# A change to a kernel

A Trainium2 kernel in raw Bass. Each change is traced through the code before it is run; then its result is given, and at the end why.

## The inputs

From the reference program:

~~~python
kernel_name = 'mk_conv_seq_d4_conv_nhwc256_ffa9a0'
~~~

The reference program's inputs, by name, type and shape:

~~~text
x: float32 [2, 64, 64, 256]
L0_conv_Wq: float32 [256, 256]
L0_conv_Wk: float32 [256, 256]
L0_conv_Wv1: float32 [256, 256]
L0_conv_Wv2: float32 [256, 256]
L0_conv_Wo: float32 [256, 256]
L0_conv_ln_agg_g: float32 [256]
L0_conv_ln_agg_b: float32 [256]
L0_conv_W1: float32 [256, 512]
L0_conv_b1: float32 [512]
L0_conv_W2: float32 [512, 256]
L0_conv_b2: float32 [256]
L0_conv_ln_out_g: float32 [256]
L0_conv_ln_out_b: float32 [256]
L1_conv_ln_gamma: float32 [256]
L1_conv_ln_beta: float32 [256]
L1_conv_w_q: float32 [256, 256]
L1_conv_b_q: float32 [256]
L1_conv_w_k: float32 [256, 256]
L1_conv_b_k: float32 [256]
L1_conv_w_v: float32 [256, 256]
L1_conv_b_v: float32 [256]
L1_conv_w_p: float32 [256, 256]
L1_conv_b_p: float32 [256]
L2_conv_Wq: float32 [256, 256]
L2_conv_Wk: float32 [256, 256]
L2_conv_Wv1: float32 [256, 256]
L2_conv_Wv2: float32 [256, 256]
L2_conv_Wo: float32 [256, 256]
L2_conv_ln_agg_g: float32 [256]
L2_conv_ln_agg_b: float32 [256]
L2_conv_W1: float32 [256, 512]
L2_conv_b1: float32 [512]
L2_conv_W2: float32 [512, 256]
L2_conv_b2: float32 [256]
L2_conv_ln_out_g: float32 [256]
L2_conv_ln_out_b: float32 [256]
L3_conv_kernel: float32 [3, 3, 256]
~~~

## The kernel

This version passes the check below. Parts that the changes do not touch are left out, as marked.

~~~python
from contextlib import ExitStack
import numpy as np
import concourse.bass as bass
from concourse import mybir
F32 = mybir.dt.float32
F32R = mybir.dt.float32r
ALU = mybir.AluOpType
ACT = mybir.ActivationFunctionType
AX_X = mybir.AxisListType.X
AX_XY = mybir.AxisListType.XY
P = 128
B, N, E, H = 2, 64, 256, 8
D = E // H
# ... lines 14 to 16 left out
R = P // D
# ... lines 18 to 26 left out
TOK = N * N
# ... lines 28 to 45 left out
CREDIT = 96
def after(step, per=1, nth=None):
    return step.number * per + (per if nth is None else nth) + CREDIT
def slot_after(step, dmas=1):
    return (step.pair + 1) * (16 * dmas) + CREDIT
def credit(nc, sems):
    with nc.Block() as block:
        @block.gpsimd
        def _(pool):
            for sem in sems:
                pool.sem_inc(sem, CREDIT)
# ... lines 57 to 59 left out
        def _(pool):
            for sem in sems:
                pool.sem_clear(sem)
def settle(eng, sem):
    eng.sem_inc(sem, 1)
def inverse_root(eng, lib, variance, root, to, tmp, sem, step):
    lib.reciprocal(to, root).then_inc(sem, 1)
    eng.wait_ge(sem, after(step, 5, 1))
    lib.tensor_tensor(tmp, to, to, ALU.mult).then_inc(sem, 1)
    eng.wait_ge(sem, after(step, 5, 2))
    lib.tensor_tensor(tmp, tmp, variance, ALU.mult).then_inc(sem, 1)
    eng.wait_ge(sem, after(step, 5, 3))
    lib.tensor_scalar(tmp, tmp, -0.5, 1.5, ALU.mult, ALU.add).then_inc(sem, 1)
    eng.wait_ge(sem, after(step, 5, 4))
    lib.tensor_tensor(to, to, tmp, ALU.mult).then_inc(sem, 1)
    eng.wait_ge(sem, after(step, 5))
def high_part(lib, to, of):
    return lib.tensor_copy(to, of)
def triangle_layer(nc, consts, x, w, out, name):
    with ExitStack() as ctx:
# ... lines 80 to 83 left out
        psum = ctx.enter_context(nc.psum_tensor(f"{name}_psum", [P, 8, BANK], F32))
# ... lines 85 to 91 left out
        scores = sb("scores", [P, R * N, N])
        scores_i = scores[:, :, :].rearrange("p (r i) l -> p r i l", r=R)
        neg_max = sb("neg_max", [P, R * N])[:, :]
        neg_max_i = neg_max.rearrange("p (r i) -> p r i", r=R)
        work = sb("work", [P, 15744])
        at = [0]
        def part(n):
            at[0] += n
            assert at[0] <= 15744
            return work[:, at[0] - n:at[0]]
        x_row = [part(2 * E).rearrange("p (t c) -> p t c", t=2) for _ in range(2)]
        x_col = [part(2 * E).rearrange("p (t c) -> p t c", t=2) for _ in range(2)]
# ... lines 104 to 112 stand in the diff
        v1_diag = part(E * 32)
        prod_d = [part(CU * N) for _ in range(2)]
        prod_p = [part(CU * N) for _ in range(2)]
        a_sb = [part(HPOOL * N) for _ in range(2)]
        probs = part(2 * R * N)
        x_pair, x_res, x_pairT, hn, hT, on = (part(E) for _ in range(6))
        o_sb = part(REGIONS * P).rearrange("p (k i j) -> p k i j", k=REGIONS, i=2)
        reluT = part(F)
# ... lines 121 to 131 left out
        with nc.Block() as block:
            @block.sync
            def _(sp):
                for dst, src in ((wv1, w["Wv1"]), (w1, w["W1"]), (w2, w["W2"])):
                    sp.dma_start(dst[:, :, :], src.rearrange("(k p) n -> p k n", p=P)).then_inc(weights_in, 16)
                wo_rows = w["Wo"].rearrange("(k q g) n -> g q k n", k=REGIONS, g=4)
                for g in range(4):
                    for i in range(2):
                        rows = slice(32 * g + 16 * i, 32 * g + 16 * i + 16)
                        sp.dma_start(wo[rows, :, :], wo_rows[g]).then_inc(weights_in, 16)
                for dst, src in ((agg_g, w["ln_agg_g"]), (agg_b, w["ln_agg_b"]), (b1, w["b1"]), (b2, w["b2"])):
                    sp.dma_start(dst[:, :], src.rearrange("(k p) -> p k", p=P), allow_slow_non_contiguous=True).then_inc(weights_in, 16)
                for dst, src in ((out_g, w["ln_out_g"]), (out_b, w["ln_out_b"])):
                    sp.dma_start(dst[:, :], src.rearrange("(a n) -> a n", a=1).to_broadcast([P, E])).then_inc(weights_in, 16)
            @block.tensor
            def _(pe):
                pe.wait_ge(weights_in, 16 * WEIGHTS)
                for f in range(FC):
                    for k in range(KC):
                        mm = nc.tensor.matmul(psum[:, 0, f:f + 1], w1[:, k, f * P:f * P + P], b2[:, k:k + 1],
                                              start=(k == 0), stop=(k == KC - 1))
                mm.then_inc(b1_mm, 1)
            @block.vector
            def _(dve):
                for i in range(2):
                    ins = nc.vector.tensor_reduce(row_mask[:, i:i + 1],
                                                  eye.rearrange("p (g i q) -> p i g q", g=4, i=2)[:, i], AX_XY, ALU.add)
                ins.then_inc(mask_made, 1)
                dve.wait_ge(b1_mm, 1)
                nc.vector.tensor_tensor(b1[:, :], b1[:, :], psum[:, 0, 0:FC], ALU.subtract).then_inc(b1_made, 1)
                nc.vector.tensor_tensor(agg_b[:, :], agg_b[:, :], b2[:, :], ALU.add).then_inc(b_made, 1)
# ... lines 163 to 170 stand in the diff
                 "probs_ready", "a_mm", "a_copy", "d_ready", "p_ready", "unit_mm",
                 "o_copy", "wo_mm", "h0_ready", "stats1", "mean1", "stats2",
                 "mean2", "root", "rstd", "hn_ready", "hT_mm", "hT_copy", "w1_mm",
                 "relu_ready", "w2_mm", "on_ready", "scaled", "out_ready", "out_stored",
                 "settled", "sp_settled")
        s = {k: sem(k) for k in names}
        credit(nc, s.values())
        rows_in, cols_in = (s["rows_in0"], s["rows_in1"]), (s["cols_in0"], s["cols_in1"])
        with nc.Fori(0, B) as b:
            def group_steps(eng, body):
                half = b * (GROUPS // 2)
                body(Step(half, -1), None)
                for g in range(2):
                    body(Step(half, g), (0, g))
                with eng.Fori(0, GROUPS // 2 - 2) as i:
                    for u in range(2):
                        body(Step(half + i, 2 + u), (i, 2 + u))
                for g in (GROUPS - 2, GROUPS - 1):
# ... lines 189 to 196 stand in the diff
                        sp.wait_ge(s["xT_mm"], after(g - 2))
                        for t in range(2):
                            sp.dma_start(x_row[g.slot][:, t, :],
                                         x_toks[bass.ds(b, 1), bass.ds(i * 2 + t, 1)].rearrange("a s p c -> p (a s c)")
                                         ).then_inc(rows_in[g.slot], 16)
                            for j in range(2):
                                sp.dma_start(x_col[g.slot][N * j:N * j + N, t, :],
                                             x_cols[bass.ds(b, 1), bass.ds(i * 2 + t, 1), j].rearrange("a s r c -> r (a s c)")
                                             ).then_inc(cols_in[g.slot], 16)
                    half = b * (GROUPS // 2)
                    load(Step(half, 0), 0)
                    for dst, src in ((wq, w["Wq"]), (wk, w["Wk"]), (wv2, w["Wv2"])):
                        sp.dma_start(dst, src.rearrange("(k p) n -> p k n", p=P)).then_inc(s["qkv_in"], 16)
                    load(Step(half, 1), 1)
                    with sp.Fori(0, GROUPS // 2 - 1) as i:
                        for u in range(2):
# ... lines 213 to 221 stand in the diff
                        nxt = g + 1
                        if where is None or g.odd < GROUPS - 1:
                            pe.wait_ge(rows_in[nxt.slot], slot_after(nxt, 2))
                            pe.wait_ge(cols_in[nxt.slot], slot_after(nxt, 4))
                            pe.wait_ge(s["rowT_copy"], after(nxt - 1))
                            pe.wait_ge(s["colT_copy"], after(nxt - 1))
                            for bank, src in ((t_bank[0], x_row[nxt.slot]), (t_bank[1], x_col[nxt.slot])):
                                for k in range(KC):
                                    for t in range(2):
                                        c = (k * 2 + t) * P
                                        mm = nc.tensor.transpose(psum[:, bank, c:c + P], src[:, t, k * P:k * P + P], eye)
                            mm.then_inc(s["xT_mm"], 1)
                        if where is not None:
                            pe.wait_ge(s["v2_copy"], after(g - 1))
                            for a in range(2):
                                for k in range(KC):
                                    mm = nc.tensor.matmul(v2_psum[:, a, :], colT[g.slot][:, k, a * P:(a + 1) * P],
                                                          wv2[:, k, :], start=(k == 0), stop=(k == KC - 1))
                            mm.then_inc(s["v2_mm"], 1)
                        if where is None or g.odd < GROUPS - 1:
                            if where is None:
                                pe.wait_ge(s["qkv_in"], (b + 1) * 48 + CREDIT)
# ... lines 244 to 251 stand in the diff
                                    for k in range(KC):
                                        mm = nc.tensor.matmul(psum[:, bank, t * 2 * P:(t + 1) * 2 * P],
                                                              wt[:, k, t * P:t * P + P], src[:, k],
                                                              start=(k == 0), stop=(k == KC - 1))
# ... lines 256 to 270 stand in the diff
                def _(act):
                    def body(g, where):
                        nxt = g + 1
                        if where is None or g.odd < GROUPS - 1:
                            act.wait_ge(s["xT_mm"], after(nxt))
                            act.wait_ge(s["qk_mm"], after(nxt - 1))
                            nc.scalar.activation(rowT[:, :, :], psum[:, t_bank[0], :].rearrange("p (k n) -> p k n", k=KC),
                                                 ACT.Copy).then_inc(s["rowT_copy"], 1)
                        if where is not None:
                            i, u = where
                            act.wait_ge(s["v2_mm"], after(g))
                            for odd in range(2):
                                of = v2_psum[N * odd:N * odd + N, :, :]
                                for twice in range(2):
                                    rows = slice(N * twice, N * twice + N)
                                    to = v2[rows, :, bass.ds((i * 2 + u) * 4, 4)].rearrange("p n (a b) -> p b n a", b=2)[:, odd]
                                    ins = nc.scalar.activation(to, of.rearrange("p a n -> p n a"), ACT.Copy)
                            ins.then_inc(s["v2_copy"], 1)
                        if where is None or g.odd < GROUPS - 1:
                            act.wait_ge(s["qk_mm"], after(nxt))
                            act.wait_ge(s["scores_mm"], after(nxt - 2))
# ... lines 292 to 312 stand in the diff
                    def body(g, where):
                        nxt = g + 1
                        if where is None or g.odd < GROUPS - 1:
                            dve.wait_ge(s["xT_mm"], after(nxt))
                            dve.wait_ge(s["v2_mm"], after(nxt - 2))
                            nc.vector.tensor_copy(colT[nxt.slot], psum[:, t_bank[1], :].rearrange("p (k n) -> p k n", k=KC)
                                                  ).then_inc(s["colT_copy"], 1)
                        if where is not None and where[1] > 0:
# ... lines 321 to 335 stand in the diff
                        nc.vector.tensor_reduce(group_max, scores[:, :, bass.ds((i * 2 + u) * 4, 4)], AX_X, ALU.max
                                                ).then_inc(s["group_max"], 1)
                        dve.wait_ge(s["group_max"], after(g))
                        nc.vector.tensor_tensor(neg_max, neg_max, group_max, ALU.max).then_inc(s["maxima"], 1)
                    def after_maxima(g):
                        return g.number + 2 * b + 2 + CREDIT
                    nc.vector.memset(neg_max, float(np.finfo(np.float32).min)).then_inc(s["maxima"], 1)
                    group_steps(dve, body)
# ... lines 344 to 346 left out
                    nc.vector.tensor_scalar(neg_max, neg_max, -1.0 / float(np.sqrt(D)), None, ALU.mult
# ... lines 348 to 351 left out
            ND, NPL = len(ORDINAL["D"]), len(ORDINAL["P"])
            LOW = P
            LAST_LOW = ORDINAL["D"][LOW // CU - 1]
            A, OW, T, V, Y, X, Z = (0, 1), 2, 3, 4, 5, 6, 7
# ... lines 356 to 360 left out
            def first_channel(u):
                e = UNITS[u]
                return (0 if e == "D" else HD * D) + ORDINAL[e].index(u) * CU
            def pair_steps(eng, body):
# ... lines 365 to 370 left out
                with eng.Fori(0, HALF - 2) as i:
# ... lines 372 to 375 left out
            def single_steps(eng, body):
# ... lines 377 to 382 left out
                with eng.Fori(2, PAIRS - 2) as n:
# ... lines 384 to 386 left out
            def after_root(n, nth=5, per=5):
                return (n.number + b - 1) * per + nth + CREDIT
# ... lines 389 to 395 left out
            with nc.Block() as block:
                @block.sync
                def _(sp):
                    def load_pair(m, i):
                        sp.wait_ge(s["pairT_mm"], after(m - 1))
                        sp.dma_start(x_pair, x_toks[bass.ds(b, 1), bass.ds(i, 1)].rearrange("a s p c -> p (a s c)")
                                     ).then_inc(s["pair_in"], 16)
                    def load_res(m, i):
                        sp.wait_ge(s["h0_ready"], after(m - 1))
                        sp.dma_start(x_res, x_toks[bass.ds(b, 1), bass.ds(i, 1)].rearrange("a s p c -> p (a s c)")
                                     ).then_inc(s["res_in"], 16)
                    def store(m, i):
                        sp.wait_ge(s["out_ready"], after(m))
                        sp.dma_start(out_toks[bass.ds(b, 1), bass.ds(i, 1)].rearrange("a s p c -> p (a s c)"),
# ... lines 410 to 428 left out
                def _(pe):
                    def unit(n, u):
                        if UNITS[u] == "D":
                            k = ORDINAL["D"].index(u)
# ... lines 433 to 451 left out
                    def body(n, prep, units, dense, last, i):
# ... lines 453 to 488 left out
                        if prep:
                            pe.wait_ge(s["probs_ready"], after(nxt))
                            a_bank = psum[:, T, :].rearrange("p (t r j) -> p t r j", t=2, r=R)
                            for r in range(R):
# ... lines 493 to 520 left out
                def _(act):
                    def body(n, prep, units, dense, last, i):
                        nxt, prv, old = n + 1, n - 1, n - 2
                        if last:
                            act.wait_ge(s["w1_mm"], after(old))
                            act.wait_ge(s["w2_mm"], after(old - 1))
                            for f in range(FC):
                                ins = nc.scalar.activation(reluT[:, f * P:f * P + P], psum[:, Z, f * P:f * P + P],
                                                           ACT.Relu, bias=b1[:, f:f + 1])
                            ins.then_inc(s["relu_ready"], 1)
                        if prep:
                            act.wait_ge(s["a_copy"], after(nxt - 1))
                            for c in range(2 * R):
                                r, ii = divmod(c, 2)
                                ins = nc.scalar.activation(
                                    psum[:, T, c * N:c * N + N],
                                    scores_i[:, r, bass.ds((i + 1) * 2 + ii, 1), :].rearrange("p a l -> p (a l)"),
                                    ACT.Exp, bias=neg_max_i[:, r, bass.ds((i + 1) * 2 + ii, 1)], scale=1.0 / float(np.sqrt(D)),
                                    accum_out=sums[nxt.slot][:, c:c + 1])
                            ins.then_inc(s["exp_ready"], 1)
# ... lines 541 to 546 left out
                        if prep:
                            act.wait_ge(s["pairT_mm"], after(nxt))
                            act.wait_ge(s["v1_mm"], after(nxt - 1))
                            nc.scalar.activation(x_pairT, psum[:, V, 0:E], ACT.Copy).then_inc(s["pairT_copy"], 1)
# ... lines 551 to 555 left out
                        if prep:
# ... lines 557 to 559 left out
                            nc.scalar.activation(a_sb[nxt.slot], psum[:, T, HD * N:H * N], ACT.Copy)
                            nc.scalar.activation(psum[:, A[nxt.slot], 0:HD * N], psum[:, T, 0:HD * N], ACT.Copy
# ... lines 562 to 567 left out
                        if dense:
                            act.wait_ge(s["hT_mm"], after(prv))
                            act.wait_ge(s["w2_mm"], after(prv - 1))
                            for k in range(KC):
                                ins = nc.scalar.activation(hT[:, k * P:k * P + P], psum[:, Y, k * P:k * P + P], ACT.Identity,
                                                           bias=agg_b[:, k:k + 1], scale=agg_g[:, k:k + 1])
                            ins.then_inc(s["hT_copy"], 1)
                        if prep:
                            act.wait_ge(s["v1_mm"], after(nxt))
                            act.wait_ge(s["v1_diag_zero"], b + 1 + CREDIT)
                            act.wait_ge(s["unit_mm"], after(nxt - 1, NU, LAST_LOW + 1))
                            put_v1(0).then_inc(s["v1_low"], 1)
                        if units:
                            act.wait_ge(s["unit_mm"], after(n, NU))
                            act.wait_ge(s["wo_mm"], after(n - 1))
                            for ii in range(2):
                                ins = nc.scalar.activation(o_sb[:, :, ii, :],
                                                           psum[:, OW, 0:E].rearrange("p (k j) -> p k j", k=REGIONS),
                                                           ACT.Copy, scale=row_mask[:, ii:ii + 1])
                            ins.then_inc(s["o_copy"], 1)
# ... lines 588 to 590 left out
                    def put_v1(upper):
                        for ii in range(2):
                            rows = slice(N * ii, N * ii + N)
                            first = v1_diag[rows, LOW * 32 * upper + 16 * ii:]
                            to = bass.AP(first.tensor, first.offset,
                                         [list(first.ap[0]), [64 * 32, 2], [4 * 32 + 1, 16], [32, 4]])
                            ins = nc.scalar.activation(to, psum[rows, V, E + LOW * upper:E + LOW * upper + LOW].rearrange(
                                "p (k q g) -> p k q g", k=2, g=4), ACT.Copy)
                        return ins
                    pair_steps(act, body)
                @block.vector
                def _(dve):
                    def unit(n, k):
# ... lines 604 to 606 left out
                        dve.wait_ge(s["unit_mm"], product_free(n, k, "D"))
                        nc.vector.tensor_tensor(prod_d[k % 2].rearrange("p (d j) -> p d j", d=CU), v2[:, c:c + CU, :],
                                                psum[:, A[n.slot], (c // D) * N:(c // D + 1) * N].unsqueeze(1).to_broadcast([P, CU, N]),
                                                ALU.mult).then_inc(s["d_ready"], 1)
                    def body(n, prep, units, dense, last, i):
                        nxt, prv, old = n + 1, n - 1, n - 2
                        if isinstance(i, int) and i == -1:
                            nc.vector.memset(psum[:, X, E:E + 8], 1.0).then_inc(s["small_set"], 1)
                            nc.vector.memset(eps, EPS_TRI).then_inc(s["small_set"], 1)
                            dve.wait_ge(s["small_set"], b * 2 + 2 + CREDIT)
# ... lines 617 to 627 left out
                        if prep:
# ... lines 629 to 632 left out
                            nc.vector.tensor_tensor(probs.rearrange("p (c l) -> p c l", c=2 * R),
                                                    psum[:, T, :].rearrange("p (c l) -> p c l", c=2 * R),
                                                    inv.unsqueeze(2).to_broadcast([P, 2 * R, N]), ALU.mult
# ... lines 636 to 671 left out
                def _(pool):
                    def unit(n, k):
                        c = HD * D + k * CU
                        h = c // D - HD
# ... lines 676 to 696 left out
def global_layer(nc, consts, x, w, xn_dram, q_dram, out):
# ... lines 698 to 701 left out
    with ExitStack() as ctx:
# ... lines 703 to 706 left out
        psum = ctx.enter_context(nc.psum_tensor("global_psum", [P, 8, BANK], F32))
# ... lines 708 to 718 left out
        def part(n):
            at[0] += n
            return work[:, at[0] - n:at[0]]
        x_in = [part(T4 * E).rearrange("p (t c) -> p t c", t=T4) for _ in range(2)]
        centred = part(T4 * E).rearrange("p (t c) -> p t c", t=T4)
        xn = [part(T4 * E).rearrange("p (t c) -> p t c", t=T4) for _ in range(2)]
        xnT = part(KC * BANK).rearrange("p (k n) -> p k n", k=KC)
        qT_out = [part(KC * BANK).rearrange("p (k n) -> p k n", k=KC) for _ in range(2)]
        k_sum = part(KC * BANK).rearrange("p (k n) -> p k n", k=KC)
        v_sum = part(T4 * E).rearrange("p (t c) -> p t c", t=T4)
        stats, mv = part(T4 * 6), part(T4 * 2)
        rstd, root, tmp, variance = (part(T4) for _ in range(4))
        at[0] = 0
        rows = [part(TOK) for _ in range(2)]
        qT = [part(KC * P).rearrange("p (k n) -> p k n", k=KC) for _ in range(2)]
        xn_in = [part(E) for _ in range(2)]
        xn_bp = [part(E) for _ in range(2)]
        y = [part(E) for _ in range(2)]
        maxima, row_max = part(CHUNK), part(1)
        neg_max = [part(1) for _ in range(2)]
        EXPS = 4
        sums, total = [part(EXPS) for _ in range(2)], part(1)
        inv = [part(1) for _ in range(2)]
# ... lines 742 to 750 left out
            def _(sp):
                n = 0
                for dst, src in ((wq, w["w_q"]), (wk, w["w_k"]), (wv, w["w_v"]), (wp, w["w_p"])):
                    sp.dma_start(dst[:, :, :], src.rearrange("(k p) n -> p k n", p=P)).then_inc(weights_in, 16)
                    n += 1
                for dst, src in ((bq, w["b_q"]), (bk, w["b_k"]), (bv, w["b_v"])):
                    sp.dma_start(dst[:, :], src.rearrange("(k p) -> p k", p=P), allow_slow_non_contiguous=True).then_inc(weights_in, 16)
                    n += 1
                for dst, src in ((gamma, w["ln_gamma"]), (beta, w["ln_beta"]), (bp, w["b_p"])):
                    sp.dma_start(dst[:, :], src.rearrange("(a n) -> a n", a=1).to_broadcast([P, E])).then_inc(weights_in, 16)
                    n += 1
                sp.wait_ge(weights_in, 16 * n)
            WEIGHTS = 10
            @block.tensor
            def _(pe):
                pe.wait_ge(weights_in, 16 * WEIGHTS)
                for k in range(KC):
                    for m in range(KC):
                        mm = nc.tensor.transpose(psum[:, 0, (m * KC + k) * P:(m * KC + k + 1) * P], wv[:, k, m * P:m * P + P], eye)
                mm.then_inc(wvT_mm, 1)
                pe.wait_ge(wvT_copy, 1)
                for k in range(KC):
                    for m in range(KC):
                        nc.tensor.matmul(psum[:, 1, k * E:(k + 1) * E], wvT[:, m, k * P:k * P + P], wp[:, m, :],
                                         start=(m == 0), stop=(m == KC - 1))
                pe.wait_ge(bv_wide, 1)
                for m in range(KC):
                    mm = nc.tensor.matmul(psum[:, 2, 0:E], bv_rows[:, m, 0:P], wp[:, m, :],
                                          start=(m == 0), stop=(m == KC - 1))
                mm.then_inc(fold_mm, 1)
            @block.vector
            def _(dve):
                dve.wait_ge(weights_in, 16 * WEIGHTS)
                nc.vector.tensor_copy(bv_rows[:, :, 0:P], bv[:, :].unsqueeze(2).to_broadcast([P, KC, P])).then_inc(bv_wide, 1)
                dve.wait_ge(wvT_mm, 1)
                nc.vector.tensor_copy(wvT[:, :, 0:E], psum[:, 0, :].rearrange("p (m c) -> p m c", m=KC)).then_inc(wvT_copy, 1)
                dve.wait_ge(fold_mm, 1)
                nc.vector.tensor_copy(wv[:, :, :], psum[:, 1, :].rearrange("p (k n) -> p k n", k=KC)).then_inc(fold_copy, 1)
                nc.vector.tensor_tensor(bp[:, :], bp[:, :], psum[:, 2, 0:E], ALU.add).then_inc(bp_total, 1)
                dve.wait_ge(fold_copy, 1)
                dve.wait_ge(bp_total, 1)
        names = ("x_in0", "x_in1", "xn_out0", "xn_out1", "q_out0", "q_out1", "stats", "mean", "variance", "root", "rstd",
                 "centred", "scaled", "xn_ready", "xT_mm", "xT_copy", "qk_mm", "v_mm", "q_copy", "k_sum", "k_high", "k_low", "v_sum", "v_high", "v_low",
                 "qT_in0", "qT_in1", "res_in0", "res_in1", "res_ready", "scores_mm", "scores_copy",
# ... lines 795 to 801 left out
        with nc.Fori(0, B) as b:
            def group_steps(eng, body):
                half = b * (G // 2)
                body(Step(half, -1), None, True, False)
                with eng.Fori(0, G // 2 - 1) as i:
# ... lines 807 to 810 left out
            with nc.Block() as block:
                @block.sync
                def _(sp):
                    def load(g, i):
                        sp.wait_ge(s["centred"], after(g - 2, T4))
                        sp.dma_start(x_in[g.slot], toks[bass.ds(b, 1), bass.ds(i, 1)].rearrange("a g (t p) c -> p (a g t) c", p=P)
                                     ).then_inc(x_loaded[g.slot], 16)
                    def store(g, i):
                        sp.wait_ge(s["xn_ready"], after(g))
                        sp.dma_start(xn_toks[bass.ds(b, 1), bass.ds(i, 1)].rearrange("a g (t p) c -> p (a g t) c", p=P),
                                     xn[g.slot]).then_inc(xn_stored[g.slot], 16)
                        sp.wait_ge(s["q_copy"], after(g, KC))
                        for k in range(KC):
                            sp.dma_start(q_dram[bass.ds(b, 1), k, :, bass.ds(i * BANK, BANK)].rearrange("a p n -> p (a n)"),
# ... lines 825 to 840 left out
                def _(dve):
                    def norm(g):
                        dve.wait_ge(x_loaded[g.slot], slot_after(g))
                        dve.wait_ge(s["centred"], after(g - 1, T4))
                        for t in range(T4):
                            ins = nc.vector.bn_stats(stats[:, 6 * t:6 * t + 6], x_in[g.slot][:, t, :])
                        ins.then_inc(s["stats"], 1)
                        dve.wait_ge(s["stats"], after(g))
                        settle(dve, s["settled"])
                        for t in range(T4):
                            ins = nc.vector.bn_aggr(mv[:, 2 * t:2 * t + 2], stats[:, 6 * t:6 * t + 6])
                        ins.then_inc(s["mean"], 1)
# ... lines 853 to 861 left out
                    def body(g, i, ahead, now):
                        if ahead:
                            norm(g + 1)
                        if now:
                            keys, tiles = bass.ds(i * BANK, BANK), bass.ds(i * T4, T4)
# ... lines 867 to 876 left out
                def _(pool):
                    def body(g, i, low):
                        pool.wait_ge(s["centred"], after(g, T4))
                        pool.wait_ge(xn_stored[(g - 2).slot], slot_after(g - 2))
                        pool.wait_ge(s["xT_mm"], after(g - 1))
# ... lines 882 to 888 left out
                    def split(g, i):
                        pool.wait_ge(s["k_high"], after(g))
                        keys, tiles = bass.ds(i * BANK, BANK), bass.ds(i * T4, T4)
# ... lines 892 to 904 left out
                def _(pe):
                    def body(g, i, ahead, now):
                        if now:
                            pe.wait_ge(s["xT_copy"], after(g, KC))
                            pe.wait_ge(s["q_copy"], after(g - 1, KC))
# ... lines 910 to 915 left out
                            mm.then_inc(s["qk_mm"], 1)
# ... lines 917 to 924 left out
                        if ahead:
# ... lines 926 to 930 left out
                            mm.then_inc(s["xT_mm"], 1)
                    group_steps(pe, body)
                @block.scalar
                def _(act):
                    def body(g, i, ahead, now):
                        if now:
                            act.wait_ge(s["xT_mm"], after(g))
                            act.wait_ge(s["v_mm"], after(g - 1))
                            for k in range(KC):
                                nc.scalar.activation(xnT[:, k, :], psum[:, k, :], ACT.Copy).then_inc(s["xT_copy"], 1)
                        if ahead:
                            act.wait_ge(s["variance"], after(g + 1))
                            nc.scalar.activation(root, variance, ACT.Sqrt).then_inc(s["root"], 1)
                        if now:
                            act.wait_ge(s["qk_mm"], after(g))
                            act.wait_ge(q_stored[(g - 2).slot], slot_after(g - 2, KC))
                            for k in range(KC):
                                nc.scalar.activation(qT_out[g.slot][:, k, :], psum[:, 2 + k, :], ACT.Identity,
                                                     bias=bq[:, k:k + 1]).then_inc(s["q_copy"], 1)
                            act.wait_ge(s["k_low"], after(g - 1))
                            for k in range(KC):
                                nc.scalar.activation(k_sum[:, k, :], psum[:, 4 + k, :], ACT.Identity,
                                                     bias=bk[:, k:k + 1]).then_inc(s["k_sum"], 1)
                    group_steps(act, body)
# ... lines 955 to 957 left out
            def tile_steps(eng, body):
# ... lines 959 to 961 left out
                with eng.Fori(0, HALF - 2) as i:
# ... lines 963 to 968 left out
            with nc.Block() as block:
                @block.sync
                def _(sp):
                    def load(m, i):
                        sp.wait_ge(s["q_low"], after(m - 2))
                        sp.dma_start(qT[m.slot], q_dram[bass.ds(b, 1), :, :, bass.ds(i * P, P)].rearrange("a k p n -> p (a k) n")
                                     ).then_inc(qT_loaded[m.slot], 16)
                    def load_res(m, i):
                        sp.wait_ge(s["res_ready"], after(m - 2))
                        sp.dma_start(xn_in[m.slot], xn_tiles[bass.ds(b, 1), bass.ds(i, 1)].rearrange("a s p c -> p (a s c)")
                                     ).then_inc(res_loaded[m.slot], 16)
                    def store(m, i):
                        sp.wait_ge(s["y_ready"], after(m))
                        sp.dma_start(out_tiles[bass.ds(b, 1), bass.ds(i, 1)].rearrange("a s p c -> p (a s c)"),
# ... lines 983 to 1003 left out
                def _(pe):
                    def body(n, scores, probs, dense, i):
                        nxt, prv = n + 1, n - 1
                        def run(what, c):
                            if what == "S" and scores:
                                if c == 0:
                                    pe.wait_ge(s["q_low"], after(nxt))
                                if c >= 2:
                                    pe.wait_ge(s["scores_copy"], after(nxt, CHUNK, c - 1))
                                else:
                                    pe.wait_ge(s["scores_copy"], after(nxt - 1, CHUNK, CHUNK + c - 1))
                                keys = slice(c * BANK, (c + 1) * BANK)
# ... lines 1016 to 1019 left out
                                mm.then_inc(s["scores_mm"], 1)
                            if what == "T" and probs:
# ... lines 1022 to 1026 left out
                                for t in range(T4):
                                    mm = nc.tensor.transpose(psum[:, TB[c % 2], t * P:t * P + P],
                                                             rows[n.slot][:, c * BANK + t * P:c * BANK + (t + 1) * P], eye)
# ... lines 1030 to 1045 left out
                def _(act):
                    def body(n, scores, probs, dense, i):
                        nxt, prv = n + 1, n - 1
                        for c in range(CHUNK):
                            if scores:
                                act.wait_ge(s["scores_mm"], after(nxt, CHUNK, c + 1))
                                if c == 0:
                                    act.wait_ge(s["pT_mm"], after(nxt - 2, CHUNK))
                                nc.scalar.activation(rows[nxt.slot][:, c * BANK:(c + 1) * BANK], psum[:, SB[c % 2], :],
                                                     ACT.Copy).then_inc(s["scores_copy"], 1)
                        if scores:
                            act.wait_ge(s["neg_max"], after(nxt))
                            for e in range(EXPS):
                                part_ = rows[nxt.slot][:, e * (TOK // EXPS):(e + 1) * (TOK // EXPS)]
                                nc.scalar.activation(part_, part_, ACT.Exp, bias=neg_max[nxt.slot], scale=scale,
                                                     accum_out=sums[nxt.slot][:, e:e + 1]).then_inc(s["exp_ready"], 1)
                    tile_steps(act, body)
                @block.vector
                def _(dve):
                    def split_q(m):
                        dve.wait_ge(qT_loaded[m.slot], slot_after(m))
                        dve.wait_ge(s["scores_mm"], after(m - 2, CHUNK))
                        high_part(nc.vector, q_high[:, m.slot], qT[m.slot]).then_inc(s["q_high"], 1)
                        dve.wait_ge(s["q_high"], after(m))
                        nc.vector.tensor_tensor(q_low[:, m.slot], qT[m.slot], q_high[:, m.slot].bitcast(F32), ALU.subtract
                                                ).then_inc(s["q_low"], 1)
                    def body(n, scores, probs, dense, i):
# ... lines 1073 to 1084 left out
                        for at_, op in enumerate(ORDER):
                            what, c = op[0], int(op[1:])
                            if what == "S" and scores:
                                dve.wait_ge(s["scores_copy"], after(nxt, CHUNK, c + 1))
                                nc.vector.tensor_reduce(maxima[:, c:c + 1], rows[nxt.slot][:, c * BANK:(c + 1) * BANK],
# ... lines 1090 to 1115 left out
                def _(pool):
                    with pool.Fori(0, HALF) as i:
                        for u in range(2):
                            m = Step(b * HALF + i, u)
                            pool.wait_ge(res_loaded[m.slot], slot_after(m))
                            pool.wait_ge(s["y_ready"], after(m - 1 - u))
                            nc.gpsimd.tensor_tensor(xn_bp[m.slot], xn_in[m.slot], bp[:, :], ALU.add
                                                    ).then_inc(s["res_ready"], 1)
        clear(nc, [weights_in, wvT_mm, wvT_copy, bv_wide, fold_mm, fold_copy, bp_total, *s.values()])
def conv_layer(nc, consts, x, taps, out):
    G = N // 8
    NP = N + 2
    with ExitStack() as ctx:
# ... lines 1129 to 1132 left out
        psum = ctx.enter_context(nc.psum_tensor("conv_psum", [P, 8, BANK], F32))
# ... lines 1134 to 1141 left out
        names = ("taps_in", "cleared", "x_in0", "x_in1", "xT_mm", "image_copy", "summed", "products", "back_mm", "back_copy", "out0", "out1", "sp_settled")
# ... lines 1143 to 1147 left out
        with nc.Block() as block:
            @block.sync
            def _(sp):
                for k in range(KC):
                    sp.dma_start(tap[:, k, :], taps.rearrange("a b (k p) -> k p (a b)", p=P)[k], allow_slow_non_contiguous=True).then_inc(s["taps_in"], 16)
                sp.wait_ge(s["taps_in"], 16 * KC + CREDIT)
            @block.gpsimd
            def _(pool):
                nc.gpsimd.memset(image[:, 0, :], 0.0).then_inc(s["cleared"], 1)
            @block.vector
            def _(dve):
                nc.vector.memset(image[:, 1, :], 0.0).then_inc(s["cleared"], 1)
                dve.wait_ge(s["cleared"], 2 + CREDIT)
# ... lines 1161 to 1164 left out
        with nc.Fori(0, B) as b:
            half = b * (G // 2)
            def steps(eng, body):
                for g in range(-2, 2):
                    body(Step(half, g), g, True, g >= 0)
                with eng.Fori(0, G // 2 - 2) as i:
# ... lines 1171 to 1174 left out
            with nc.Block() as block:
                @block.sync
                def _(sp):
                    def load(g, i):
                        sp.wait_ge(s["xT_mm"], after(g - 2))
                        sp.dma_start(x_in[g.slot][:, :, :], toks[bass.ds(b, 1), bass.ds(i, 1)].rearrange("a g (t p) c -> p (a g t) c", p=P)
                                     ).then_inc(x_loaded[g.slot], 16)
                    def store(g, i):
                        sp.wait_ge(s["back_copy"], after(g))
                        sp.dma_start(out_toks[bass.ds(b, 1), bass.ds(i, 1)].rearrange("a g (t p) c -> p (a g t) c", p=P),
                                     tile[g.slot][:, :, :]).then_inc(stored[g.slot], 16)
                    for g in range(4):
                        load(Step(half, g), g)
                    with sp.Fori(0, G // 2 - 2) as i:
                        for u in range(2):
                            load(Step(half + i, 4 + u), i * 2 + 4 + u)
                            store(Step(half + i, u), i * 2 + u)
                    for g in range(G - 4, G):
                        store(Step(half, g), g)
                    for g in (G - 2, G - 1):
                        sp.wait_ge(stored[g % 2], slot_after(Step(half, g)))
                    settle(sp, s["sp_settled"])
                @block.tensor
                def _(pe):
                    def body(g, i, ahead, now):
                        nxt = g + 2
                        if ahead:
# ... lines 1202 to 1207 left out
                            mm.then_inc(s["xT_mm"], 1)
# ... lines 1209 to 1223 left out
                def _(act):
                    def body(g, i, ahead, now):
                        if now:
                            act.wait_ge(s["image_copy"], rows_in(g, i))
                            act.wait_ge(s["back_mm"], after(g - 2))
                            for q, (dy, dx) in enumerate(PROD):
                                for k in range(KC):
                                    nc.scalar.activation(prod[g.slot][:, q, k, :].rearrange("p (r c) -> p r c", c=N),
                                                         img[:, k, bass.ds(i * 8 + dy, 8), dx:dx + N], ACT.Copy,
                                                         scale=tap[:, k, dy * 3 + dx:dy * 3 + dx + 1]).then_inc(s["products"], 1)
                        if ahead:
                            nxt = g + 2
                            act.wait_ge(s["xT_mm"], after(nxt))
                            for k in range(KC):
                                nc.scalar.activation(img[:, k, bass.ds((i + 2) * 8 + 1, 8), 1:N + 1],
                                                     psum[:, 2 * nxt.slot + k, :].rearrange("p (r c) -> p r c", c=N), ACT.Copy
# ... lines 1240 to 1251 left out
                def _(dve):
                    def body(g, i, ahead, now):
                        if now:
                            dve.wait_ge(s["image_copy"], rows_in(g, i))
                            dve.wait_ge(s["back_mm"], after(g - 2))
                            for a, (dy, dx) in enumerate(SUMS):
                                for k in range(KC):
                                    to = acc[g.slot][:, k, :].rearrange("p (r c) -> p r c", c=N)
                                    plus = img[:, k, bass.ds(i * 8 + 1, 8), 1:N + 1] if a == 0 else to
                                    if a:
                                        dve.wait_ge(s["summed"], after(g, NS, (a - 1) * KC + k + 1))
                                    nc.vector.scalar_tensor_tensor(
                                        out=to, in0=img[:, k, bass.ds(i * 8 + dy, 8), dx:dx + N],
                                        scalar=tap[:, k, dy * 3 + dx:dy * 3 + dx + 1], in1=plus,
                                        op0=ALU.mult, op1=ALU.add).then_inc(s["summed"], 1)
                    steps(dve, body)
def conv_seq_kernel(nc, x, l0, l1, l2, taps, ident, pick, out):
    x1, x2, x3, xn = (nc.dram_tensor(k, (B, N, N, E), F32).ap() for k in ("x1", "x2", "x3", "xn"))
    q_dram = nc.dram_tensor("qT", (B, KC, P, TOK), F32).ap()
# ... lines 1271 to 1276 left out
            def _(sp):
                sp.dma_start(consts["eye"][:, :], ident[:, P:2 * P]).then_inc(consts_in, 16)
                sp.wait_ge(consts_in, 16)
# ... lines 1280 to 1301 left out
~~~

## The check

Each version is built for the chip and then run in the instruction-level simulator with its race detector on. The run must end, and the outputs must be finite and agree with the reference within bounds. A version can fail by a data race, a semaphore race, a deadlock, NaN or inf, wrong values, a read of memory that it has not written, or a refusal by the build. The simulator fills memory that was never written with NaN and refuses most reads of bytes that still belong to an earlier tile.

## Change 1, to the kernel above

~~~diff
--- before.py
+++ after.py
@@ -104,9 +104,7 @@
         rowT = part(KC * 2 * P).rearrange("p (k n) -> p k n", k=KC)
         colT = [part(KC * 4 * N).rearrange("p (k n) -> p k n", k=KC) for _ in range(2)]
         kT = [part(2 * 2 * P).rearrange("p (t n) -> p t n", t=2) for _ in range(2)]
-        q_diag_all = part(2 * 2 * 4 * R * N)
-        q_diag = [q_diag_all[:, k * 8 * R * N:(k + 1) * 8 * R * N].rearrange("p (t l r i) -> p t l r i", t=2, l=4, r=R)
-                  for k in range(2)]
+        qT = [part(2 * 2 * P).rearrange("p (t n) -> p t n", t=2) for _ in range(2)]
         wq, wk, wv2 = (part(KC * E).rearrange("p (k n) -> p k n", k=KC) for _ in range(3))
         group_max = part(R * N)
         at[0] = 0
@@ -163,8 +161,8 @@
                 dve.wait_ge(b1_made, 1)
                 dve.wait_ge(b_made, 1)
                 dve.wait_ge(mask_made, 1)
-        names = ("qkv_in", "rows_in0", "rows_in1", "cols_in0", "cols_in1", "diag_zero", "xT_mm", "rowT_copy",
-                 "colT_copy", "v2_mm", "v2_copy", "qk_mm", "kT_copy", "q0_copy", "q1_copy",
+        names = ("qkv_in", "rows_in0", "rows_in1", "cols_in0", "cols_in1", "xT_mm", "rowT_copy",
+                 "colT_copy", "v2_mm", "v2_copy", "qk_mm", "kT_copy", "q_copy",
                  "scores_mm", "scores_copy", "group_max", "maxima",
                  "pair_in", "res_in", "v1_diag_zero", "small_set", "pairT_mm",
                  "pairT_copy", "v1_mm", "v1_low", "v1_high", "exp_ready", "inv_ready",
@@ -189,8 +187,8 @@
                     body(Step(half, g), (0, g))
             with nc.Block() as block:
                 t_bank, qk_bank = (0, 1), (2, 3)
-                v2_psum = psum[:, 4, :].rearrange("p (a n) -> p a n", a=2)
-                s_psum = psum[:, 6:8, :].rearrange("p a n -> p (a n)")
+                v2_psum = psum[:, 4:6, E:2 * E]
+                s_psum = psum[:, 4:8, 0:E]
                 @block.sync
                 def _(sp):
                     def load(g, i):
@@ -213,9 +211,6 @@
                             load(Step(half + i, 2 + u), i * 2 + 2 + u)
                     sp.wait_ge(weights_in, 16 * WEIGHTS)
                     settle(sp, s["sp_settled"])
-                @block.gpsimd
-                def _(pool):
-                    nc.gpsimd.memset(q_diag_all, 0.0).then_inc(s["diag_zero"], 1)
                 @block.tensor
                 def _(pe):
                     def body(g, where):
@@ -244,8 +239,7 @@
                             pe.wait_ge(s["rowT_copy"], after(nxt))
                             pe.wait_ge(s["colT_copy"], after(nxt))
                             pe.wait_ge(s["kT_copy"], after(nxt - 1))
-                            pe.wait_ge(s["q0_copy"], after(nxt - 1))
-                            pe.wait_ge(s["q1_copy"], after(nxt - 1))
+                            pe.wait_ge(s["q_copy"], after(nxt - 1))
                             for bank, wt, src in ((qk_bank[0], wq, colT[nxt.slot]),
                                                   (qk_bank[1], wk, rowT[:, :, :])):
                                 for t in range(2):
@@ -256,15 +250,16 @@
                             mm.then_inc(s["qk_mm"], 1)
                         if where is not None:
                             pe.wait_ge(s["kT_copy"], after(g))
-                            pe.wait_ge(s["q0_copy"], after(g))
-                            pe.wait_ge(s["q1_copy"], after(g))
+                            pe.wait_ge(s["q_copy"], after(g))
                             pe.wait_ge(s["scores_copy"], after(g - 1))
                             for l in range(4):
-                                for t in range(2):
-                                    mm = nc.tensor.matmul(s_psum[N * t:N * t + N, l * R * N:(l + 1) * R * N],
-                                                          kT[g.slot][:, t, l * N:l * N + N],
-                                                          q_diag[g.slot][:, t, l].rearrange("p r i -> p (r i)"),
-                                                          start=True, stop=True)
+                                for r in range(R):
+                                    for t in range(2):
+                                        rows = slice(D * r, D * r + D)
+                                        mm = nc.tensor.matmul(s_psum[N * t:N * t + N, r, l * N:l * N + N],
+                                                              kT[g.slot][rows, t, l * N:l * N + N],
+                                                              qT[g.slot][rows, t, l * N:l * N + N],
+                                                              start=True, stop=True, tile_position=(D * r, N * t))
                             mm.then_inc(s["scores_mm"], 1)
                     group_steps(pe, body)
                 @block.scalar
@@ -292,21 +287,11 @@
                             nc.scalar.activation(kT[nxt.slot][:, :, :],
                                                  psum[:, qk_bank[1], :].rearrange("p (t n) -> p t n", t=2),
                                                  ACT.Copy).then_inc(s["kT_copy"], 1)
-                            if where is None:
-                                act.wait_ge(s["diag_zero"], b + 1 + CREDIT)
-                            for r in range(2):
-                                ins = q_copy(nc.scalar, nxt, r)
-                            ins.then_inc(s["q0_copy"], 1)
                         if where is not None:
                             act.wait_ge(s["scores_mm"], after(g))
-                            nc.scalar.activation(scores[:, :, bass.ds((i * 2 + u) * 4, 4)],
-                                                 s_psum.rearrange("p (l n) -> p n l", l=4), ACT.Copy
+                            nc.scalar.activation(scores_i[:, :, :, bass.ds((i * 2 + u) * 4, 4)],
+                                                 s_psum.rearrange("p r (l i) -> p r i l", l=4), ACT.Copy
                                                  ).then_inc(s["scores_copy"], 1)
-                    def q_copy(eng, g, r):
-                        rows = slice(D * r, D * r + D)
-                        return eng.activation(q_diag[g.slot][rows, :, :, r, :],
-                                              psum[rows, qk_bank[0], :].rearrange("p (t l i) -> p t l i", t=2, l=4),
-                                              ACT.Copy)
                     group_steps(act, body)
                 @block.vector
                 def _(dve):
@@ -321,15 +306,9 @@
                             max_over_l(g - 1, where[0], where[1] - 1)
                         if where is None or g.odd < GROUPS - 1:
                             dve.wait_ge(s["qk_mm"], after(nxt))
-                            dve.wait_ge(s["kT_copy"], after(nxt))
-                            if where is None:
-                                dve.wait_ge(s["diag_zero"], b + 1 + CREDIT)
-                            dve.wait_ge(s["q0_copy"], after(nxt))
-                            for r in range(2, R):
-                                rows = slice(D * r, D * r + D)
-                                ins = nc.vector.tensor_copy(q_diag[nxt.slot][rows, :, :, r, :],
-                                                            psum[rows, qk_bank[0], :].rearrange("p (t l i) -> p t l i", t=2, l=4))
-                            ins.then_inc(s["q1_copy"], 1)
+                            dve.wait_ge(s["scores_mm"], after(nxt - 2))
+                            nc.vector.tensor_copy(qT[nxt.slot], psum[:, qk_bank[0], :].rearrange("p (t n) -> p t n", t=2)
+                                                  ).then_inc(s["q_copy"], 1)
                     def max_over_l(g, i, u):
                         dve.wait_ge(s["scores_copy"], after(g))
                         dve.wait_ge(s["maxima"], after_maxima(g - 1))
~~~

### Trace

1. The hunks in order.
 - Work layout: `q_diag_all` (2·2·4·4·64 = 4096 words) gives way to two `qT` slots of 512 words. `wq`, `wk`, `wv2` and `group_max` move down.
 - Names: `diag_zero`, `q0_copy` and `q1_copy` go; `q_copy` comes.
 - PSUM views: `v2_psum` moves from bank 4 to columns 256..511 of banks 4 and 5. `s_psum` moves from banks 6, 7 to columns 0..255 of banks 4 to 7.
 - The Pool memset block goes.
 - PE waits: `q_copy` replaces the two q waits, before qk and before scores.
 - Scores: 8 matmuls of K=128 become 32 of K=32 with `tile_position`.
 - ACT: its half of the q copies goes, and the scores copy is reshaped.
 - DVE: one full q copy, with a wait on `scores_mm`.

2. Space and layout. The work area shrinks by 3072 words, so `assert at[0] <= 15744` stays safe. `qT` is written by the DVE copy before PE reads it, under `q_copy`, and the copy fills all 128 partitions and 512 columns. The zeros from the memset served only the off-diagonal blocks of `q_diag`. No printed line reads those now, so the removed `diag_zero` waits leave no reader behind.

3. Is the arithmetic the same? Bank 2 holds q as partition (r, d), column t·256 + l·64 + i, and bank 3 holds k likewise. The old product put head (t, r) at partition 64t + j, column l·256 + r·64 + i. The new one writes `s_psum[N * t:N * t + N, r, l * N:l * N + N]` from rows 32r..32r+31 of both operands. That is the same sum over 32 channels. The copy `"p r (l i) -> p r i l"` goes into `scores_i[:, :, :, ds(...)]`, where `scores_i` splits the same (r i) axis. Shapes are [128, 4, 64, 4] on both sides, so the values match.

4. Tile legality. Operand rows start at 0, 32, 64, 96, and outputs start at 0 or 64. `tile_position=(D * r, N * t)` agrees with both starts, as the Trainium skill's TensorE page asks. Different row tiles of one tiling mode must not write one bank and quadrant at once. Here r selects bank 4 + r, so a bank sees one row tile among the scores, and t=0 and t=1 write disjoint partitions. That hazard is absent by construction.

5. Accumulation bits. `start=True` of a score matmul clears the bits of the whole bank over its quadrants, including v2's columns. Could it cut a v2 group open? Each v2 group runs k=0, k=1 back to back on PE before the scores are issued, and cleared bits leave data in place. Finished v2 data survives.

6. The q chain. For nxt=2, DVE waits `qk_mm` after(2) and `scores_mm` after(0), so `qT[0]` is overwritten only once scores(0) has read it. PE issues qk(3) after `q_copy` after(2), which frees bank 2. For nxt=0 the target `scores_mm` after(-2) lies below what is already counted and passes within the first b. DVE now reads bank 2 while ACT reads bank 3, which are separate banks, so the removed q0/kT waits are not needed for that pair.

7. Deadlock? PE body g issues qk(g+1) after q_copy(g), which DVE issued in body g-1. DVE's wait for q_copy(g+1) needs scores_mm(g-1), issued in PE body g-1. max_over_l(g-1) needs scores_copy(g-1), which follows scores_mm(g-1). No cycle appears at g=-1, 0, a middle group or GROUPS-1.

8. Banks 4 and 5 now have two users. First question: does ACT finish reading v2(g) before PE writes scores(g)? PE in body g does `mm.then_inc(s["v2_mm"], 1)`, then qk(g+1) into banks 2 and 3, then waits `kT_copy` after(g), `q_copy` after(g) and `scores_copy` after(g - 1), then writes banks 4 to 7. ACT in body g does rowT(g+1), waits `v2_mm` after(g), then issues four activations reading `v2_psum` in banks 4 and 5, ending in `ins.then_inc(s["v2_copy"], 1)`.

9. By number, g=0: PE's scores(0) needs kT_copy(0) and q_copy(0), both issued in the g=-1 bodies, and scores_copy(-1), met by the start. qk(1) in between needs rowT_copy(1), issued on ACT before v2_copy(0), and colT_copy(1) on DVE. None of these implies v2_copy(0). A middle group, g=5, gives the same: kT_copy(5), q_copy(5), scores_copy(4) and rowT_copy(6) all precede v2_copy(5) or lie on DVE. At g=GROUPS-1 qk is skipped by `if where is None or g.odd < GROUPS - 1`, so scores follow the v2 matmuls directly while ACT has only just been released to read v2. PE writes to banks 4 and 5 and ACT reads of banks 4 and 5 are therefore unordered.

10. Second question: does the scores copy(g) finish before v2(g+1) is written? In body g+1, PE waits for the transposes' inputs, `rowT_copy` and `colT_copy` after(g+1), and `pe.wait_ge(s["v2_copy"], after(g - 1))`, which for that body is v2_copy(g). On ACT, v2_copy(g) comes before kT_copy(g+1) and scores_copy(g). So PE may write v2(g+1) in columns 256..511 of banks 4 and 5 while ACT reads columns 0..255 of all four banks. `scores_copy` after(g) is waited on only later, before scores(g+1). This pair is open too.

11. Do disjoint columns save it? The bytes never overlap: 0..255 against 256..511. The Trainium skill's PSUM page says that two engines on one bank and quadrant at the same time collide whichever columns they touch, a TensorE write against a ScalarE read included, and it advises guarding by bank. v2 output covers 128 partitions and each score output covers 64, so quadrants are shared. Before the change v2 had bank 4 and scores had 6 and 7, so the missing waits did no harm. The removed `dve.wait_ge(s["q0_copy"], after(nxt))` had kept ACT and DVE apart on bank 2.

12. The remaining row-tile hazard: v2 and scores are both PE writes in banks 4 and 5, v2 using all rows. TensorE matmuls complete in program order, and each v2 write is full height, so this is weaker than steps 9 and 10.

13. Weighing. Values, slots, counts and tile positions hold up. The fault met first is scores(g) on PE against the v2 copy(g) on ACT in banks 4 and 5, already at g=0, and again at the last group with no qk matmuls between. Scores copy against the next v2 follows. The forecast is a data race in the form of a PSUM bank conflict. The doubt left is whether the detector takes disjoint columns of one bank as a conflict.

Verdict before the run: it fails with a data race (chance of passing: 20 in 100).

### Result

The version failed with a data race.

~~~text
PsumBankConflict: PSUM bank conflict (core 0): Activation READ(tri0_psum) and the earlier PE WRITE(tri0_psum) both use PSUM bank 4, partitions 0-31, and nothing orders them: the earlier instruction is PE instruction #45 and engine Activation is only synchronized with PE instructions through #36.
Prior Instruction I-474 :  PE Matmult wait:S[tri0_scores_copy]>=R[PE_tmp_407] out=[dt.float32@tri0_psum_set+2048:[[4096, 64], [1, 64]]] in=[dt.float32@tri0_work_set+4608:[[15744, 32], [1, 64]], dt.float32@tri0_work_set+3584:[[15744, 32], [1, 64]]] start_tensor_calc=True stop_tensor_calc=True tile_size=(32, 64) tile_position=(0, 0) 
Current Instruction I-893 : ACT Activation wait:S[tri0_v2_mm]>=R[Activation_tmp_875] out=[dt.float32@tri0_v2_set:[[16384, 64], [64, 256], [2, 2]]] in=[dt.float32@tri0_psum_set+2304:[[4096, 64], [1, 256], [512, 2]], 0, 1, 0] func=ActivationFunctionType.Copy 
~~~

## Trying a fix

Step 9 found this fault. Activation's v2 copy, I-893, follows PE only through #36 by `v2_mm`, while scores matmul #45 writes bank 4 without a `v2_copy` wait for the same group. Step 10's reverse pair needs `scores_copy` before the next v2 matmuls.

~~~diff
--- before.py
+++ after.py
@@ -229,4 +229,5 @@
                         if where is not None:
                             pe.wait_ge(s["v2_copy"], after(g - 1))
+                            pe.wait_ge(s["scores_copy"], after(g - 1))
                             for a in range(2):
                                 for k in range(KC):
@@ -252,5 +253,5 @@
                             pe.wait_ge(s["kT_copy"], after(g))
                             pe.wait_ge(s["q_copy"], after(g))
-                            pe.wait_ge(s["scores_copy"], after(g - 1))
+                            pe.wait_ge(s["v2_copy"], after(g))
                             for l in range(4):
                                 for r in range(R):
~~~

In banks 4 and 5 the order becomes v2(g), v2_copy(g), scores(g), scores_copy(g), v2(g+1), so both pairs close; the moved wait still guards banks 6 and 7. ACT issues v2_copy(g) before it waits for qk_mm(g+1) or scores_mm(g), and scores_copy(g-1) needs only scores_mm(g-1), so no cycle arises. The counts stay the same. The remaining risk is a fault of the new row tiles or the single q copy that the first message hid. Chance of passing: 88 in 100.

The patched version passed the check.

The run confirms that with the two waits placed this way no bank conflict or deadlock is reported and the values hold; it was not run on a chip. The patch cures the fault. Neither hunk was tested alone. It gives up the overlap of each scores matmul group with ACT's v2 copy, and of each v2 matmul group with the previous scores copy. The kept `pe.wait_ge(s["v2_copy"], after(g - 1))` is now implied.

"`scores_copy(g-1) needs only scores_mm(g-1)`" is too narrow: ACT's queue puts kT_copy(g) first, which waits for qk_mm(g). PE issues both in body g-1, so there is still no cycle.

## Why change 1 failed

The rule is in the Trainium skill's PSUM page: two engines on one bank and quadrant need ordering, whatever columns they touch. On a chip an overlap raises `PSUM_COLLISION` and mostly corrupts the read.

Before the change v2 had bank 4 to itself and the scores had banks 6 and 7. Waiting one body late for `v2_copy`, and for `scores_copy` only before the scores, was then enough.

The trace in hindsight. Steps 8 and 9 decided it, and step 11 rightly refused to let disjoint columns excuse the pair.

Step 10's second pair, scores copy(g) against v2(g+1), is not named by the message, and no run shows it alone. It follows from the printed waits, and the patched version closes it with `scores_copy` before the v2 matmuls.

The result settles step 13's doubt: the detector counts disjoint columns of one bank as a conflict.

To carry over. When a change moves two PSUM views into a shared bank and quadrant, check for each pair of different engines that a wait orders every access of one view against the other view's, even if their columns are disjoint.
